# A change to a kernel

A Trainium2 kernel in raw Bass. Each change is traced through the code before it is run; then its result is given, and at the end why.

## The inputs

From the reference program:

~~~python
kernel_name = 'mk_seq_preln_d1_jaxref_r8_d4a0fb'
~~~

The reference program's inputs, by name, type and shape:

~~~text
L0_attn_x: float32 [2, 1024, 128]
L0_attn_Wq: float32 [512, 128]
L0_attn_Wk: float32 [512, 128]
L0_attn_Wv: float32 [1024, 128]
L0_attn_Wg: float32 [1024, 128]
L0_attn_Wo: float32 [128, 1024]
L0_attn_gn_weight: float32 [1024]
L0_attn_gn_bias: float32 [1024]
L0_ffn_centroids: float32 [8, 128]
L0_ffn_ln_g: float32 [8, 128]
L0_ffn_ln_b: float32 [8, 128]
L0_ffn_W1: float32 [8, 128, 512]
L0_ffn_b1: float32 [8, 512]
L0_ffn_W2: float32 [8, 512, 128]
L0_ffn_b2: float32 [8, 128]
~~~

## The kernel

This version passes the check below. Parts that the changes do not touch are left out, as marked.

~~~python
from contextlib import ExitStack
import numpy as np
import concourse.bass as bass
from concourse import mybir
F32 = mybir.dt.float32
F32R = mybir.dt.float32r
I32 = mybir.dt.int32
U32 = mybir.dt.uint32
ALU = mybir.AluOpType
ACT = mybir.ActivationFunctionType
AX = mybir.AxisListType
ds = bass.ds
P = 128
B, T, HID = 2, 1024, 128
H, D, V = 8, 64, 128
NC = T // P
HP = H // 2
E, F = 8, 512
FC = F // P
EPS = 1e-5
NTOK = B * T
NT = NTOK // P
SLOTS = NT + E - 1
RING = 4
LOADS = 8
ROW = 2 * HID + 8
ROWS = E * NTOK + (SLOTS - NT) * P
_at = 0
def _col(n):
    global _at
    _at += n
    return slice(_at - n, _at)
C_ID = _col(P)
C_COS = _col(NC * D)
C_SIN = _col(NC * D)
C_GV = _col(H)
C_EPS = _col(H)
C_GCV = _col(HP * V)
C_MASK = _col(H * P)
C_TRI = _col(P)
C_SLOT = _col(SLOTS)
C_SLOT_ROW = _col(SLOTS)
C_BASE = _col(E)
C_FIRST = _col(E)
C_STEP = _col(E * NT)
C_TOK = _col(NT)
C_ONES = _col(P)
C_ALL = _at
def constants():
# ... lines 50 to 54 left out
    cos = np.concatenate([np.cos(ang), np.cos(ang)], 1)
    sin = np.concatenate([-np.sin(ang), np.sin(ang)], 1)
    c[:, C_COS] = cos.reshape(NC, P, D).transpose(1, 0, 2).reshape(P, -1)
    c[:, C_SIN] = sin.reshape(NC, P, D).transpose(1, 0, 2).reshape(P, -1)
    gamma = 1.0 - 2.0 ** (-5.0 - np.arange(H, dtype=np.float64))
    c[:, C_GV] = gamma[None, :] ** (P - i)[:, None]
    c[:, C_EPS] = D * EPS * gamma[None, :] ** (-2.0 * i)[:, None]
    for half in range(2):
        c[half * D:(half + 1) * D, C_GCV] = np.repeat(gamma[half::2] ** P, V)
    causal = (i[None, :] >= i[:, None]).astype(np.float64)
    order = [2 * p + half for half in range(2) for p in range(HP)]
    c[:, C_MASK] = (causal[:, None, :] * gamma[order][None, :, None] ** -i[:, None, None].astype(np.float64)).reshape(P, -1)
    c[:, C_TRI] = i[:, None] < i[None, :]
    c[:, C_SLOT] = np.arange(SLOTS)
    c[:, C_SLOT_ROW] = P * np.arange(SLOTS)
# ... lines 70 to 76 left out
def preln_retention_moe_kernel(nc, x_in, wqkvg_in, wo_in, gn_in, cen_in, lng_in, lnb_in,
                               w1_in, b1_in, w2_in, b2_in, const_in, out):
    ctx = ExitStack()
    with ctx:
        def sb(name, shape, dt=F32):
            return ctx.enter_context(nc.sbuf_tensor(name, shape, dt))
        def sem(name):
            return ctx.enter_context(nc.semaphore(name))
        bucket = nc.dram_tensor("bucket", (ROWS, ROW), F32, kind="Internal").ap()
        cst = sb("cst", [P, C_ALL])
# ... lines 87 to 99 left out
        xn = sb("xn", [P, B, HID])
        xT_hi = sb("xT_hi", [P, B, P], F32R)
        xT_lo = sb("xT_lo", [P, B, P], F32R)
        rot = sb("rot", [P, 4, 512])
        rot_sin = sb("rot_sin", [P, 2, 512])
        kg = sb("kg", [P, B, 512])
        v_sb = sb("v_sb", [P, B, H * V])
        qkT = sb("qkT", [P, 4, 512])
        prob = sb("prob", [P, B, 2, 512])
        state = sb("state", [P, B, HP * V])
# ... lines 110 to 128 left out
        ve_u, rs_u, mean_u, nb_u = [small[:, 158 + 16 * k:174 + 16 * k].rearrange("p (b h) -> p b h", b=B) for k in range(4)]
        tmp_u = [small[:, 222 + 8 * k:230 + 8 * k] for k in range(3)]
        bankA, bankB, bankC, bankD = [ctx.enter_context(nc.psum_tensor(f"bank{c}", [P, 512], F32)) for c in "ABCD"]
        ring = [bankA, bankD, bankB, bankC]
        bankU = [[ctx.enter_context(nc.psum_tensor(f"bankU{b}{par}", [P, 512], F32)) for par in range(2)] for b in range(B)]
        route = sb("route", [P, 128])
        best, first = [route[:, 2 * k:2 * k + 2] for k in range(2)]
        eq, chosen, before, placed = [route[:, 16 + 16 * k:32 + 16 * k].rearrange("p (b e) -> p b e", b=B) for k in range(4)]
# ... lines 137 to 148 left out
        resid = sgf[:, 1536:2048].rearrange("p (r n) -> p r n", r=RING)
        exT = sgf[:, 2048:2048 + 2 * P].rearrange("p (a t) -> p a t", a=2)
        hidT = sgf[:, 2560:3584].rearrange("p (a c t) -> p a c t", a=2, c=FC)
        w1_cur = sb("w1_cur", [P, 2, F])
        w2_cur = sb("w2_cur", [P, RING, F])
        b1_cur = sb("b1_cur", [P, RING, FC])
        ident = cst[:, C_ID]
        cos_t = cst[:, C_COS].rearrange("p (n d) -> p n d", d=D)
        sin_t = cst[:, C_SIN].rearrange("p (n d) -> p n d", d=D)
        mask_t = cst[:, C_MASK].rearrange("p (a n) -> p a n", a=2)
        x_in_sem = [sem(f"x_in_sem{i}") for i in range(2)]
        id_in = sem("id_in")
        c_in = [sem(f"c_in{i}") for i in range(2)]
        w_in = [sem(f"w_in{i}") for i in range(3)]
        small_in = sem("small_in")
        wo_in_sem = sem("wo_in_sem")
# ... lines 165 to 172 left out
        qk_mm, rot_mul, rot_add = sem("qk_mm"), sem("rot_mul"), sem("rot_add")
        v_mm, v_done = sem("v_mm"), sem("v_done")
        qkT_mm, qkT_done = sem("qkT_mm"), sem("qkT_done")
        sc_mm, sc_done = sem("sc_mm"), sem("sc_done")
        u_mm, u_var, u_rstd, z_done = sem("u_mm"), sem("u_var"), sem("u_rstd"), sem("z_done")
        kg_done, decayed, st_mm, st_done = sem("kg_done"), sem("decayed"), sem("st_mm"), sem("st_done")
        zT_mm, za_done, y_done, y_dve = sem("zT_mm"), sem("za_done"), sem("y_done"), sem("y_dve")
        wo_mm, x2_done = sem("wo_mm"), sem("x2_done")
        z_var, z_rstd, z_nb, z2_done, rn_done, rs_done = (sem(n) for n in ("z_var", "z_rstd", "z_nb", "z2_done", "rn_done", "rs_done"))
# ... lines 182 to 198 left out
        def _(sp):
            def load_experts():
                sp.dma_start(w1[:, :], w1_in).then_inc(w1_in_sem, 16)
                sp.dma_start(w2[:, :, :, :], w2_in).then_inc(w2_in_sem, 16)
                sp.dma_start(b1[:, :], b1_in).then_inc(b_in[0], 16)
                sp.dma_start(b2_rep[:, :], b2_in.partition_broadcast(P)).then_inc(b_in[1], 16)
            x_rows = x_in.rearrange("b (n p) d -> p b n d", p=P)
            for b in range(B):
                sp.dma_start(x_all[:, b, 0:2, :], x_rows[:, b, 0:2, :]).then_inc(x_in_sem[0], 16)
            sp.dma_start(cst[:, C_ID], const_in[:, C_ID]).then_inc(id_in, 16)
            for i in range(3):
                sp.dma_start(w_raw[:, 1024 * i:1024 * i + 1024], wqkvg_in[:, 1024 * i:1024 * i + 1024]).then_inc(w_in[i], 16)
            sp.dma_start(cst[:, P:C_GCV.start], const_in[:, P:C_GCV.start]).then_inc(c_in[0], 16)
            for b in range(B):
                sp.dma_start(x_all[:, b, 2:NC, :], x_rows[:, b, 2:NC, :]).then_inc(x_in_sem[1], 16)
            sp.dma_start(cst[:, C_GCV.start:C_ALL], const_in[:, C_GCV.start:C_ALL]).then_inc(c_in[1], 16)
            sp.dma_start(gn[:, :, :], gn_in).then_inc(small_in, 16)
            sp.dma_start(cen[:, :], cen_in).then_inc(small_in, 16)
            sp.dma_start(lng[:, :], lng_in).then_inc(small_in, 16)
            sp.dma_start(lnb[:, :], lnb_in).then_inc(small_in, 16)
            sp.dma_start(wo[:, :, :], wo_in).then_inc(wo_in_sem, 16)
            sp.wait_ge(filled, 1)
            blocks = bucket[0:E * NTOK, :].rearrange("(e n p r) c -> p e n (r c)", e=E, n=NC, p=P)
            fill_row = fill[:, :].unsqueeze(1)
            for n in range(NC):
                if n == 2:
                    load_experts()
                sp.dma_start(blocks[:, :, n, :], fill_row.broadcast_to([P, E, 2 * ROW])).then_inc(fill_in[n], 16)
            sp.dma_start(bucket[E * NTOK:ROWS, :].rearrange("(k p) c -> p k c", p=P),
                         fill_row[:, :, 0:ROW].broadcast_to([P, SLOTS - NT, ROW])).then_inc(fill_in[NC - 1], 16)
# ... lines 229 to 237 left out
        def _(pool):
            chain = {"base": 0, "n": 0}
            def link(ins):
                chain["n"] += 1
                ins.then_inc(pool_chain, 1)
                pool.wait_ge(pool_chain, chain["base"] + chain["n"])
# ... lines 244 to 249 left out
            def rstd(out_ap, in_ap):
                return pool.tensor_tensor(out_ap, in_ap, half_row[:, 0:in_ap.shape[1]], ALU.pow)
            def rstd_heads(n, b):
                pool.wait_ge(u_var, 2 * n + b + 1)
                link(rstd(rs_u[:, b, :], ve_u[:, b, :]))
                pool.tensor_tensor(nb_u[:, b, :], mean_u[:, b, :], rs_u[:, b, :], ALU.mult).then_inc(u_rstd, 1)
            def decay_state(n, b):
                pool.wait_ge(u_mm, 2 * n + b + 1)
                pool.tensor_tensor(state[:, b, :], state[:, b, :], cst[:, C_GCV], ALU.mult).then_inc(decayed, 1)
            def rotate(n, i):
                pool.wait_ge(rot_mul, 4 * n + i + 1)
                pool.tensor_tensor(rot[:, i, :], rot[:, i, :], rot_sin[:, i % 2, :], ALU.add).then_inc(rot_add, 1)
            def gate(n, j):
                pool.wait_ge(za_done, 4 * n + j + 1)
                y = yT[:, 2 * j:2 * j + 2, :].rearrange("p h n -> p (h n)")
                pool.tensor_tensor(y, y, sg[:, ds(n % 2, 1), 2 * j:2 * j + 2, :].rearrange("p a h n -> p (a h n)"),
                                   ALU.mult).then_inc(y_done, 1)
            def weigh_keys(n, b):
                pool.wait_ge(rot_add, 4 * n + 2 * b + 2)
                pool.tensor_tensor(kg[:, b, :].rearrange("p (h d) -> p h d", h=H),
                                   rot[:, 2 * b + 1, :].rearrange("p (h d) -> p h d", h=H),
                                   cst[:, C_GV].unsqueeze(2).broadcast_to([P, H, D]), ALU.mult).then_inc(kg_done, 1)
            def name_rows(n):
                pool.tensor_copy(rows[:, :, 2 * HID:2 * HID + 1].rearrange("p b c -> p (b c)").bitcast(U32),
                                 cst[:, C_TOK][:, ds(n * B, B)]).then_inc(id_done, 1)
            def rows_ready(n):
                pool.wait_ge(to_row_done, n + 1)
                pool.wait_ge(rn_done, n + 1)
                pool.wait_ge(rs_done, n + 1)
                pool.wait_ge(id_done, n + 1)
            def to_bucket():
                for b in range(B):
                    pool.indirect_dma_start(out=bucket, in_=rows[:, b, :], in_offset=None,
                                            out_offset=bass.IndirectOffsetOnAxis(ap=to_row[:, b:b + 1], axis=0),
                                            bounds_check=last_row, oob_is_err=False).then_inc(pay_out[b], 16)
            def step(n, prev2, prev, cur, next1, next2):
                if prev:
                    gate(n - 1, 0)
                    if cur:
                        gate(n - 1, 1)
                if next1:
                    for i in range(4):
                        rotate(n + 1, i)
                if prev:
                    gate(n - 1, 2)
                    if cur:
                        gate(n - 1, 3)
                if prev2:
                    rows_ready(n - 2)
                if cur:
                    rstd_heads(n, 0)
                if prev2:
                    to_bucket()
                if cur:
                    if prev and next1:
                        decay_state(n, 0)
                        decay_state(n, 1)
                    rstd_heads(n, 1)
                if prev:
                    pool.wait_ge(z_var, n)
                    rstd(rs_z, tmp_z[2]).then_inc(z_rstd, 1)
                    pool.wait_ge(z_rstd, 2 * n - 1)
                    link(pool.tensor_tensor(pool_z, rs_z, rs_z, ALU.mult))
                    link(pool.tensor_tensor(pool_z, pool_z, var_z, ALU.mult))
                    link(pool.tensor_tensor(pool_z, pool_z, eps_x[:, 0:B], ALU.add))
                    rstd(rs2_z, pool_z).then_inc(z_rstd, 1)
                    if prev2:
                        for b in range(B):
                            pool.wait_ge(pay_out[b], 16 * n - 16)
                    name_rows(n - 1)
                    pool.wait_ge(z2_done, n)
                    pool.tensor_tensor(rows[:, :, 0:HID], x2[:, :, :], z2[:, :, :], ALU.add).then_inc(rs_done, 1)
                if next2:
                    for b in range(B):
                        pool.wait_ge(st_mm, 2 * n + b + 1)
                        weigh_keys(n + 1, b)
            def rstd_x(i, c):
                pool.wait_ge(x_var, i + 1)
                link(rstd(rs_x[:, c], ve_x[:, c]))
                pool.tensor_tensor(nb_x[:, c], mean_x[:, c], rs_x[:, c], ALU.mult).then_inc(x_nb, 1)
            rstd_x(0, slice(0, 2 * B))
            for i in range(4):
                rotate(0, i)
            for b in range(B):
                weigh_keys(0, b)
            rstd_x(1, slice(2 * B, NT))
            step(0, False, False, True, True, True)
            step(1, False, True, True, True, True)
# ... lines 338 to 373 left out
            def x_high(n):
                act.wait_ge(xT_mm, n + 1)
                act.activation(xT_hi[:, :, :].rearrange("p b t -> p (b t)"), bankU[0][1][:, 0:B * P], ACT.Copy).then_inc(xT_hi_done, 1)
            def normalise_heads(n, b):
                act.wait_ge(u_rstd, 2 * n + b + 1)
                for h in range(H):
                    a = act.activation(z[:, b, h * V:(h + 1) * V], bankU[b][h % 2][:, (h // 2) * V:(h // 2 + 1) * V], ACT.Identity,
                                       scale=rs_u[:, b, h:h + 1], bias=nb_u[:, b, h:h + 1])
                a.then_inc(z_done, 1)
            def open_gate(n, prev2):
                for j in range(4):
                    act.wait_ge(g_mm, 4 * n + j + 1)
                    if prev2:
                        act.wait_ge(y_done, 4 * n - 7 + j)
                    act.activation(sg[:, ds(n % 2, 1), 2 * j:2 * j + 2, :].rearrange("p a h n -> p (a h n)"),
                                   ring[j][:, :], ACT.Silu).then_inc(sg_done, 1)
            def weigh_heads(n, j):
                act.wait_ge(zT_mm, 4 * n + 1 + j)
                for h in (2 * j, 2 * j + 1):
                    a = act.activation(yT[:, h, :], bankU[j // 2][j % 2][:, (h % 2) * 256:(h % 2) * 256 + 256], ACT.Identity,
                                       scale=gn[:, 0, h:h + 1], bias=gn[:, 1, h:h + 1])
                a.then_inc(za_done, 1)
            def copy_z2(n, bank):
                act.wait_ge(z2T_mm, n + 1)
                act.activation(z2T[:, :, :].rearrange("p b t -> p (b t)"), bank[:, 0:B * P], ACT.Copy).then_inc(z2T_done, 1)
            def copy_logits(n, bank):
                act.wait_ge(lg_mm, n + 1)
                act.activation(logit[:, :, :].rearrange("p b e -> p (b e)"), bank[:, 256:256 + B * E], ACT.Copy).then_inc(lg_done, 1)
            def copy_v(n):
                for i in range(4):
                    act.wait_ge(v_mm, 4 * n + i + 1)
                    act.activation(v_sb[:, i // 2, 512 * (i % 2):512 * (i % 2) + 512], ring[i][:, :], ACT.Copy).then_inc(v_done, 1)
            def copy_qk(n):
                for i in range(4):
                    act.wait_ge(qkT_mm, 4 * n + i + 1)
                    act.activation(qkT[:, i, :], ring[i][:, :], ACT.Copy).then_inc(qkT_done, 1)
            def step(n, prev2, prev, cur, next1, next2):
                if prev:
                    for j in range(4):
                        weigh_heads(n - 1, j)
                        if j == 1 and not cur:
                            copy_logits(n - 2, bankB)
                if next1:
                    open_gate(n + 1, prev)
                if next2:
                    normalise_x(n + 2)
                if cur:
                    normalise_heads(n, 0)
                if next1:
                    copy_v(n + 1)
                if prev and next1:
                    copy_z2(n - 1, bankU[0][0])
                if next2:
                    x_high(n + 2)
                if next1:
                    copy_qk(n + 1)
                if prev and next1:
                    copy_logits(n - 1, bankU[0][0])
                if cur:
                    normalise_heads(n, 1)
                if not next1:
                    copy_z2(n - 1, bankB)
                if not cur:
                    copy_logits(n - 1, bankB)
# ... lines 438 to 476 left out
        def _(pe):
            def split3(out_ap, l_hi, l_lo, r_hi, r_lo):
                pe.matmul(out_ap, l_hi, r_hi, start=True, stop=False)
                pe.matmul(out_ap, l_hi, r_lo, start=False, stop=False)
                return pe.matmul(out_ap, l_lo, r_hi, start=False, stop=True)
            def x_turn(n):
                pe.wait_ge(xn_done, n + 1)
                for b in range(B):
                    mm = pe.transpose(bankU[0][1][:, b * P:(b + 1) * P], xn[:, b, :], ident)
                mm.then_inc(xT_mm, 1)
            def project_qk(n, free, values):
                pe.wait_ge(xT_lo_done, n + 1)
                for i in range(4):
                    pe.wait_ge(free, values[i])
                    s = slice(1024 + 512 * (i % 2), 1536 + 512 * (i % 2))
                    split3(ring[i][:, :], xT_hi[:, i // 2, :], xT_lo[:, i // 2, :], w_hi[:, s], w_lo[:, s]).then_inc(qk_mm, 1)
# ... lines 493 to 504 left out
            def project_v(n, prev2, prev):
                for i in range(4):
                    if not prev:
                        pe.wait_ge(rot_mul, 4 * n + i + 1)
                    elif i == 0:
                        if prev2:
                            pe.wait_ge(x2_done, n - 1)
                        else:
                            pe.wait_ge(sg_done, 4 * n + 1)
                    elif i >= 2:
                        pe.wait_ge(st_done, 2 * n - 3 + i)
                    else:
                        pe.wait_ge(sg_done, 4 * n + 2)
                    s = slice(2048 + 512 * (i % 2), 2560 + 512 * (i % 2))
                    split3(ring[i][:, :], xT_hi[:, i // 2, :], xT_lo[:, i // 2, :], w_hi[:, s], w_lo[:, s]).then_inc(v_mm, 1)
            def turn_z(n, logits_read, has_x):
                pe.wait_ge(z_done, 2 * n + 2)
                for j in range(4):
# ... lines 523 to 526 left out
                    for h in (2 * j, 2 * j + 1):
                        for b in range(B):
                            c = (h % 2) * 256 + b * P
                            mm = pe.transpose(bankU[j // 2][j % 2][:, c:c + P], z[:, b, h * V:(h + 1) * V], ident)
                    mm.then_inc(zT_mm, 1)
            def turn_qk(n):
                for i in range(4):
                    pe.wait_ge(rot_add, 4 * n + i + 1)
                    pe.wait_ge(v_done, 4 * n + i + 1)
                    for p in range(HP):
                        mm = pe.transpose(ring[i][:, p * P:(p + 1) * P], rot[:, i, p * P:(p + 1) * P], ident)
                    mm.then_inc(qkT_mm, 1)
            def rank_tokens(n, bank):
                pe.wait_ge(chosen_done, n + 1)
                o = bank[:, 0:B * E]
                pe.matmul(o, cst[:, C_TRI], chosen.rearrange("p b e -> p (b e)"), start=True, stop=False)
                pe.matmul(o, cst[:, C_ONES], before.rearrange("p b e -> p (b e)"), start=False, stop=True).then_inc(rank_mm, 1)
            def scores(n, b):
                pe.wait_ge(qkT_done, 4 * n + 2 * b + 2)
                for h in range(H):
                    par, p = h % 2, h // 2
                    q = qkT[par * D:(par + 1) * D, 2 * b, p * P:(p + 1) * P]
                    k = qkT[par * D:(par + 1) * D, 2 * b + 1, p * P:(p + 1) * P]
                    mm = pe.matmul(ring[2 * b + par][:, p * P:(p + 1) * P], k, q, start=True, stop=True)
                    if h >= H - 2:
                        mm.then_inc(sc_mm, 1)
            def project_out_pair(n, j):
                if j % 2 == 0:
                    pe.wait_ge(y_done, 4 * n + j // 2 + 1)
                else:
                    pe.wait_ge(y_dve, j // 2 + 1)
                for h in (2 * j, 2 * j + 1):
                    for b in range(B):
                        mm = pe.matmul([bankC, bankU[0][0]][b][:, 0:HID], yT[:, h, b * P:(b + 1) * P], wo[:, h, :],
                                       start=(h == 0), stop=(h == H - 1))
                return mm
# ... lines 563 to 569 left out
            def retain(n, b, prev):
# ... lines 571 to 580 left out
                for p in range(HP):
                    for par in range(2):
                        h = 2 * p + par
                        mm = pe.matmul(bankU[b][par][:, p * V:(p + 1) * V], prob[:, b, par, p * P:(p + 1) * P],
                                       v_sb[:, b, h * V:(h + 1) * V], start=not prev, stop=True, skip_group_check=True)
                mm.then_inc(u_mm, 1)
            def update_state(n, b):
                pe.wait_ge(kg_done, 2 * n + b + 1)
                pe.wait_ge(sg_done, 4 * n + 7 + b)
                for h in range(H):
                    par, p = h % 2, h // 2
                    mm = pe.matmul([bankB, bankC][b][par * D:(par + 1) * D, p * V:(p + 1) * V],
                                   kg[:, b, h * D:(h + 1) * D], v_sb[:, b, h * V:(h + 1) * V], start=True, stop=True)
                mm.then_inc(st_mm, 1)
            def turn_z2(n, bank):
                pe.wait_ge(z2_done, n + 1)
                for b in range(B):
                    mm = pe.transpose(bank[:, b * P:(b + 1) * P], z2[:, b, :], ident)
                mm.then_inc(z2T_mm, 1)
            def logits(n, bank):
                pe.wait_ge(z2T_done, n + 1)
                for b in range(B):
                    mm = pe.matmul(bank[:, 256 + b * E:256 + (b + 1) * E], z2T[:, b, :], cen[:, :], start=True, stop=True)
                mm.then_inc(lg_mm, 1)
            def step(n, prev2, prev, cur, next1, next2):
                if cur:
                    scores(n, 0)
                    scores(n, 1)
# ... lines 609 to 635 left out
                if prev and cur:
                    if next1:
                        pe.wait_ge(sg_done, 4 * n + 5)
                    else:
                        pe.wait_ge(sc_done, 4 * n + 1)
                    project_out(n - 1)
                if not cur:
                    project_out_pair(n - 1, 2)
                    project_out_pair(n - 1, 3).then_inc(wo_mm, 1)
                if next1:
                    update_state(n, 0)
                    update_state(n, 1)
                    project_v(n + 1, prev, True)
                    if prev:
                        pe.wait_ge(z_done, 2 * n + 1)
# ... lines 651 to 659 left out
                    pe.wait_ge(z_done, 2 * n + 1)
                    x_turn(n + 2)
                if next1:
                    turn_qk(n + 1)
                if next1 and prev:
                    logits(n - 1, bankU[0][0])
            pe.wait_ge(id_in, 16)
            x_turn(0)
            pe.wait_ge(w_lo_done, 1)
# ... lines 669 to 671 left out
            pe.wait_ge(w_lo_done, 3)
            project_v(0, False, False)
            x_turn(1)
            turn_qk(0)
            step(0, False, False, True, True, True)
            pe.wait_ge(c_in[1], 16)
            pe.wait_ge(small_in, 64)
            pe.wait_ge(wo_in_sem, 16)
            step(1, False, True, True, True, True)
            with pe.Fori(2, NC - 2) as n:
                step(n, True, True, True, True, True)
            step(NC - 2, True, True, True, True, False)
            step(NC - 1, True, True, True, False, False)
            step(NC, True, True, False, False, False)
            pe.wait_ge(x2_done, NC)
            rank_tokens(NC - 1, bankA)
            for i, a in enumerate((before, chosen)):
                mm = pe.matmul(bankC[:, 0:E], cst[:, C_ONES], a[:, B - 1, :], start=(i == 0), stop=(i == 1))
            mm.then_inc(totals_mm, 1)
            pe.wait_ge(rank_read, NC)
            def turn_rows(k):
                pe.wait_ge(e_in[k % LOADS], 16 * (k // LOADS + 1))
                if k >= 2:
                    pe.wait_ge(exT_done, k - 1)
                pe.transpose([bankA, bankB][k % 2][:, 0:P], erow[:, k % LOADS, HID:2 * HID], ident).then_inc(ezT_mm, 1)
# ... lines 697 to 728 left out
        def _(eng):
            chain = {"base": 0, "n": 0}
            def link(ins):
                chain["n"] += 1
                ins.then_inc(dve, 1)
                eng.wait_ge(dve, chain["base"] + chain["n"])
            def merge_stats(st, mean, tmp):
                eng.tensor_tensor(tmp[0], st[:, :, 1], st[:, :, 4], ALU.subtract)
                eng.tensor_tensor(tmp[1], st[:, :, 2], st[:, :, 5], ALU.add)
                link(eng.tensor_tensor(tmp[2], st[:, :, 1], st[:, :, 4], ALU.add))
                eng.tensor_scalar(mean, tmp[2], -0.5, None, ALU.mult)
                link(eng.tensor_tensor(tmp[0], tmp[0], tmp[0], ALU.mult))
                link(eng.scalar_tensor_tensor(out=tmp[1], in0=tmp[0], scalar=P / 4.0, in1=tmp[1], op0=ALU.mult, op1=ALU.add))
            def x_low(n):
                eng.wait_ge(xT_hi_done, n + 1)
                eng.tensor_tensor(xT_lo[:, :, :].rearrange("p b t -> p (b t)"), bankU[0][1][:, 0:B * P],
                                  xT_hi[:, :, :].rearrange("p b t -> p (b t)").bitcast(F32), ALU.subtract).then_inc(xT_lo_done, 1)
            def rotate(n, i, prev):
                eng.wait_ge(qk_mm, 4 * n + i + 1)
                src = ring[i][:, :].rearrange("p (h d) -> p h d", h=H)
                cos = cos_t[:, ds(n, 1), :].broadcast_to([P, H, D])
                if i % 2 and prev:
                    eng.wait_ge(kg_done, 2 * n - 1 + i // 2)
                eng.tensor_tensor(rot[:, i, :].rearrange("p (h d) -> p h d", h=H), src, cos, ALU.mult)
                if i >= 2:
                    eng.wait_ge(rot_add, 4 * n + i - 1)
                swapped = ring[i][:, :].rearrange("p (h s d) -> p h s d", h=H, s=2)[:, :, ::-1, :]
                sin = sin_t[:, ds(n, 1), :].rearrange("p a (s d) -> p a s d", s=2).broadcast_to([P, H, 2, D // 2])
                eng.tensor_tensor(rot_sin[:, i % 2, :].rearrange("p (h s d) -> p h s d", h=H, s=2), swapped, sin,
                                  ALU.mult).then_inc(rot_mul, 1)
            def head_stats(n, b):
                eng.wait_ge(u_mm, 2 * n + b + 1)
                for h in range(H):
                    ins = eng.bn_stats(st_u[:, b, h, :], bankU[b][h % 2][:, (h // 2) * V:(h // 2 + 1) * V])
                link(ins)
                merge_stats(st_u[:, b, :, :], mean_u[:, b, :], tmp_u)
                eng.scalar_tensor_tensor(out=ve_u[:, b, :], in0=tmp_u[1], scalar=1.0 / V, in1=cst[:, C_EPS],
                                         op0=ALU.mult, op1=ALU.add).then_inc(u_var, 1)
            def gate(n, j):
                eng.wait_ge(za_done, 4 * n + j + 1)
                y = yT[:, 2 * j:2 * j + 2, :].rearrange("p h n -> p (h n)")
                eng.tensor_tensor(y, y, sg[:, n % 2, 2 * j:2 * j + 2, :].rearrange("p h n -> p (h n)"), ALU.mult).then_inc(y_dve, 1)
            def state_add(n, b, has_prev):
                eng.wait_ge(st_mm, 2 * n + b + 1)
                bank = [bankB, bankC][b]
                if has_prev:
                    eng.wait_ge(decayed, 2 * n - 2 + b + 1)
                    ins = eng.tensor_tensor(state[:, b, :], bank[:, :], state[:, b, :], ALU.add)
                else:
                    ins = eng.tensor_copy(state[:, b, :], bank[:, :])
                ins.then_inc(st_done, 1)
            def per_token(ap, n):
                return ap.unsqueeze(2).broadcast_to([P, B, n])
            def place_tokens(n, bank):
                eng.wait_ge(rank_mm, n + 1)
                eng.tensor_tensor(placed, bank[:, 0:B * E].rearrange("p (b e) -> p b e", b=B), chosen,
                                  ALU.mult).then_inc(rank_read, 1)
                eng.wait_ge(rank_read, n + 1)
                with nc.allow_low_precision(reason="a sum of whole numbers below 2 ** 24, one of them not zero"):
                    eng.tensor_reduce(to_row[:, :], placed, AX.X, ALU.add).then_inc(to_row_done, 1)
# ... lines 789 to 798 left out
            def step(n, prev2, prev, cur, next1, next2):
                if cur:
                    for i in range(4):
                        eng.wait_ge(sc_mm, 4 * n + i + 1)
                        eng.tensor_tensor(prob[:, i // 2, i % 2, :], ring[i][:, :], mask_t[:, i % 2, :], ALU.mult).then_inc(sc_done, 1)
                if not cur:
                    gate(n - 1, 1)
                if prev2:
                    choose(n - 2)
                if not cur:
                    gate(n - 1, 3)
                if next1:
                    for i in range(4):
                        rotate(n + 1, i, True)
                if prev2 and (next1 or not cur):
                    place_tokens(n - 2, bankA)
                if cur:
                    head_stats(n, 0)
                    head_stats(n, 1)
                if cur and not next1:
                    place_tokens(n - 2, bankC)
                if prev:
                    eng.wait_ge(wo_mm, n)
                    if cur:
                        eng.tensor_tensor(x2[:, :, :], x_all[:, :, ds(n - 1, 1), :].rearrange("p b a d -> p b (a d)"),
                                          bankA[:, 0:B * HID].rearrange("p (b d) -> p b d", b=B), ALU.add).then_inc(x2_done, 1)
                    else:
                        for b in range(B):
                            ins = eng.tensor_tensor(x2[:, b, :], x_all[:, b, n - 1, :], [bankC, bankU[0][0]][b][:, 0:HID], ALU.add)
                        ins.then_inc(x2_done, 1)
                    eng.wait_ge(x2_done, n)
                    for b in range(B):
                        ins = eng.bn_stats(st_z[:, b, :], x2[:, b, :])
                    link(ins)
                    merge_stats(st_z, mean_z, tmp_z)
                    eng.tensor_scalar(var_z, tmp_z[1], 1.0 / P, None, ALU.mult)
                    eng.tensor_scalar(tmp_z[2], tmp_z[1], 1.0 / P, EPS, ALU.mult, ALU.add).then_inc(z_var, 1)
                if next1:
                    state_add(n, 0, prev)
                    state_add(n, 1, prev)
                if prev:
                    eng.wait_ge(z_rstd, 2 * n - 1)
                    for b in range(B):
                        ins = eng.tensor_scalar(z2[:, b, :], x2[:, b, :], mean_z[:, b:b + 1], rs_z[:, b:b + 1], ALU.add, ALU.mult)
                    ins.then_inc(z2_done, 1)
                    eng.wait_ge(z2_done, n)
                    if prev2:
                        for b in range(B):
                            eng.wait_ge(pay_out[b], 16 * n - 16)
                    eng.wait_ge(z_rstd, 2 * n)
                    for b in range(B):
                        ins = eng.tensor_scalar(rows[:, b, HID:2 * HID], z2[:, b, :], rs2_z[:, b:b + 1], None, ALU.mult)
                    ins.then_inc(rn_done, 1)
                if next2:
                    x_low(n + 2)
            def x_stats(i, n0, n1):
                eng.wait_ge(x_in_sem[i], 16 * B)
                for n in range(n0, n1):
                    for b in range(B):
                        ins = eng.bn_stats(st_x[:, n * B + b, :], x_all[:, b, n, :])
                link(ins)
                c = slice(n0 * B, n1 * B)
                merge_stats(st_x[:, c, :], mean_x[:, c], [t[:, c] for t in tmp_x])
                eng.tensor_scalar(ve_x[:, c], tmp_x[1][:, c], 1.0 / P, EPS, ALU.mult, ALU.add).then_inc(x_var, 1)
# ... lines 863 to 868 left out
                eng.tensor_tensor(w_lo[:, s], w_raw[:, s], w_hi[:, s].bitcast(F32), ALU.subtract).then_inc(w_lo_done, 1)
                if i == 0:
                    x_low(0)
            eng.wait_ge(c_in[0], 16)
            eng.wait_ge(c_in[1], 16)
            eng.tensor_copy(before[:, 1, :], cst[:, C_BASE])
            for i in range(4):
                rotate(0, i, False)
            x_stats(1, 2, NC)
            x_low(1)
            step(0, False, False, True, True, True)
            step(1, False, True, True, True, True)
            links = 4 + 2 * 4 + 6
            base = chain["n"]
            with eng.Fori(2, NC - 2) as n:
                chain.update(base=(n - 2) * links + base, n=0)
                step(n, True, True, True, True, True)
                assert chain["n"] == links, chain["n"]
# ... lines 887 to 929 left out
            def finish(k):
                eng.wait_ge(y_mm, k + 1)
                eng.wait_ge(resid_done, k + 1)
                if k >= RING:
                    eng.wait_ge(e_out[k % RING], 16 * (k // RING))
                eng.tensor_tensor(eout[:, k % RING, :], bankU[1][k % 2][:, 0:HID], resid[:, k % RING, :], ALU.add).then_inc(eo_done, 1)
# ... lines 936 to 945 left out
def kernel(L0_attn_x, L0_attn_Wq, L0_attn_Wk, L0_attn_Wv, L0_attn_Wg, L0_attn_Wo, L0_attn_gn_weight, L0_attn_gn_bias,
# ... lines 947 to 949 left out
    def a(v):
        return np.asarray(v)
# ... lines 952 to 967 left out
    args = [nc.dram_tensor(f"in_{n}", v.shape, mybir.dt.from_np(v.dtype), kind="ExternalInput").ap() for n, v in ins.items()]
    out = nc.dram_tensor("out", (B, T, HID), F32, kind="ExternalOutput").ap()
# ... lines 970 to 973 left out
~~~

## The check

Each version is built for the chip and then run in the instruction-level simulator with its race detector on. The run must end, and the outputs must be finite and agree with the reference within bounds. A version can fail by a data race, a semaphore race, a deadlock, NaN or inf, wrong values, a read of memory that it has not written, or a refusal by the build. The simulator fills memory that was never written with NaN and refuses most reads of bytes that still belong to an earlier tile.

## Change 1, to the kernel above

~~~diff
--- before.py
+++ after.py
@@ -33,10 +33,10 @@
 C_ID = _col(P)
 C_COS = _col(NC * D)
 C_SIN = _col(NC * D)
-C_GV = _col(H)
-C_EPS = _col(H)
-C_GCV = _col(HP * V)
-C_MASK = _col(H * P)
+C_EPS = _col(NC * H)
+C_KCOS = _col(NC * H * D // 2)
+C_KSIN = _col(NC * H * D)
+C_MASK = _col(P)
 C_TRI = _col(P)
 C_SLOT = _col(SLOTS)
 C_SLOT_ROW = _col(SLOTS)
@@ -57,13 +57,13 @@
     c[:, C_COS] = cos.reshape(NC, P, D).transpose(1, 0, 2).reshape(P, -1)
     c[:, C_SIN] = sin.reshape(NC, P, D).transpose(1, 0, 2).reshape(P, -1)
     gamma = 1.0 - 2.0 ** (-5.0 - np.arange(H, dtype=np.float64))
-    c[:, C_GV] = gamma[None, :] ** (P - i)[:, None]
-    c[:, C_EPS] = D * EPS * gamma[None, :] ** (-2.0 * i)[:, None]
-    for half in range(2):
-        c[half * D:(half + 1) * D, C_GCV] = np.repeat(gamma[half::2] ** P, V)
-    causal = (i[None, :] >= i[:, None]).astype(np.float64)
-    order = [2 * p + half for half in range(2) for p in range(HP)]
-    c[:, C_MASK] = (causal[:, None, :] * gamma[order][None, :, None] ** -i[:, None, None].astype(np.float64)).reshape(P, -1)
+    t = np.arange(T, dtype=np.float64) - T // 2
+    rise = (gamma[None, :] ** -t[:, None]).reshape(NC, P, H).transpose(1, 0, 2)
+    c[:, C_EPS] = (D * EPS * rise * rise).reshape(P, -1)
+    for cols, table in ((C_KCOS, cos[:, 0:D // 2]), (C_KSIN, sin)):
+        table = table.astype(np.float64).reshape(NC, P, 1, -1).transpose(1, 0, 2, 3)
+        c[:, cols] = (rise[:, :, :, None] * table).reshape(P, -1)
+    c[:, C_MASK] = i[None, :] >= i[:, None]
     c[:, C_TRI] = i[:, None] < i[None, :]
     c[:, C_SLOT] = np.arange(SLOTS)
     c[:, C_SLOT_ROW] = P * np.arange(SLOTS)
@@ -100,9 +100,9 @@
         xn = sb("xn", [P, B, HID])
         xT_hi = sb("xT_hi", [P, B, P], F32R)
         xT_lo = sb("xT_lo", [P, B, P], F32R)
-        rot = sb("rot", [P, 4, 512])
+        rot_q = sb("rot_q", [P, B, 512])
+        rot_k = sb("rot_k", [P, 2, B, 512])
         rot_sin = sb("rot_sin", [P, 2, 512])
-        kg = sb("kg", [P, B, 512])
         v_sb = sb("v_sb", [P, B, H * V])
         qkT = sb("qkT", [P, 4, 512])
         prob = sb("prob", [P, B, 2, 512])
@@ -149,15 +149,25 @@
         resid = sgf[:, 1536:2048].rearrange("p (r n) -> p r n", r=RING)
         exT = sgf[:, 2048:2048 + 2 * P].rearrange("p (a t) -> p a t", a=2)
         hidT = sgf[:, 2560:3584].rearrange("p (a c t) -> p a c t", a=2, c=FC)
-        w1_cur = sb("w1_cur", [P, 2, F])
-        w2_cur = sb("w2_cur", [P, RING, F])
+        w1_cur = qkT[:, 0:2, :]
+        w2_cur = v_sb[:, :, :].rearrange("p b (r n) -> p (b r) n", n=F)
         b1_cur = sb("b1_cur", [P, RING, FC])
         ident = cst[:, C_ID]
         cos_t = cst[:, C_COS].rearrange("p (n d) -> p n d", d=D)
         sin_t = cst[:, C_SIN].rearrange("p (n d) -> p n d", d=D)
-        mask_t = cst[:, C_MASK].rearrange("p (a n) -> p a n", a=2)
+        kcos_t = cst[:, C_KCOS].rearrange("p (n h d) -> p n h d", n=NC, h=H)
+        ksin_t = cst[:, C_KSIN].rearrange("p (n m) -> p n m", n=NC)
+        eps_t = cst[:, C_EPS].rearrange("p (n h) -> p n h", n=NC)
+        mask_t = cst[:, C_MASK].unsqueeze(1).broadcast_to([P, HP, P])
+        def rotated(n, i):
+            if i % 2 == 0:
+                return rot_q[:, i // 2, :]
+            return rot_k[:, ds(n % 2, 1), i // 2, :].rearrange("p a m -> p (a m)")
+        def rotated_at(odd, i):
+            return rot_k[:, odd, i // 2, :] if i % 2 else rot_q[:, i // 2, :]
         x_in_sem = [sem(f"x_in_sem{i}") for i in range(2)]
         id_in = sem("id_in")
+        k_in = [sem(f"k_in{i}") for i in range(2)]
         c_in = [sem(f"c_in{i}") for i in range(2)]
         w_in = [sem(f"w_in{i}") for i in range(3)]
         small_in = sem("small_in")
@@ -175,7 +185,7 @@
         qkT_mm, qkT_done = sem("qkT_mm"), sem("qkT_done")
         sc_mm, sc_done = sem("sc_mm"), sem("sc_done")
         u_mm, u_var, u_rstd, z_done = sem("u_mm"), sem("u_var"), sem("u_rstd"), sem("z_done")
-        kg_done, decayed, st_mm, st_done = sem("kg_done"), sem("decayed"), sem("st_mm"), sem("st_done")
+        st_mm, st_done = sem("st_mm"), sem("st_done")
         zT_mm, za_done, y_done, y_dve = sem("zT_mm"), sem("za_done"), sem("y_done"), sem("y_dve")
         wo_mm, x2_done = sem("wo_mm"), sem("x2_done")
         z_var, z_rstd, z_nb, z2_done, rn_done, rs_done = (sem(n) for n in ("z_var", "z_rstd", "z_nb", "z2_done", "rn_done", "rs_done"))
@@ -202,21 +212,29 @@
                 sp.dma_start(w2[:, :, :, :], w2_in).then_inc(w2_in_sem, 16)
                 sp.dma_start(b1[:, :], b1_in).then_inc(b_in[0], 16)
                 sp.dma_start(b2_rep[:, :], b2_in.partition_broadcast(P)).then_inc(b_in[1], 16)
+            def load_keys_table(n0, n1, done):
+                for cols in (C_KCOS, C_KSIN):
+                    w = (cols.stop - cols.start) // NC
+                    s = slice(cols.start + n0 * w, cols.start + n1 * w)
+                    sp.dma_start(cst[:, s], const_in[:, s]).then_inc(done, 16)
             x_rows = x_in.rearrange("b (n p) d -> p b n d", p=P)
             for b in range(B):
                 sp.dma_start(x_all[:, b, 0:2, :], x_rows[:, b, 0:2, :]).then_inc(x_in_sem[0], 16)
             sp.dma_start(cst[:, C_ID], const_in[:, C_ID]).then_inc(id_in, 16)
             for i in range(3):
                 sp.dma_start(w_raw[:, 1024 * i:1024 * i + 1024], wqkvg_in[:, 1024 * i:1024 * i + 1024]).then_inc(w_in[i], 16)
-            sp.dma_start(cst[:, P:C_GCV.start], const_in[:, P:C_GCV.start]).then_inc(c_in[0], 16)
+            sp.dma_start(cst[:, P:C_KCOS.start], const_in[:, P:C_KCOS.start]).then_inc(c_in[0], 16)
+            load_keys_table(0, 1, c_in[0])
             for b in range(B):
                 sp.dma_start(x_all[:, b, 2:NC, :], x_rows[:, b, 2:NC, :]).then_inc(x_in_sem[1], 16)
-            sp.dma_start(cst[:, C_GCV.start:C_ALL], const_in[:, C_GCV.start:C_ALL]).then_inc(c_in[1], 16)
+            sp.dma_start(cst[:, C_MASK.start:C_ALL], const_in[:, C_MASK.start:C_ALL]).then_inc(c_in[1], 16)
             sp.dma_start(gn[:, :, :], gn_in).then_inc(small_in, 16)
             sp.dma_start(cen[:, :], cen_in).then_inc(small_in, 16)
             sp.dma_start(lng[:, :], lng_in).then_inc(small_in, 16)
             sp.dma_start(lnb[:, :], lnb_in).then_inc(small_in, 16)
             sp.dma_start(wo[:, :, :], wo_in).then_inc(wo_in_sem, 16)
+            load_keys_table(1, 2, k_in[0])
+            load_keys_table(2, NC, k_in[1])
             sp.wait_ge(filled, 1)
             blocks = bucket[0:E * NTOK, :].rearrange("(e n p r) c -> p e n (r c)", e=E, n=NC, p=P)
             fill_row = fill[:, :].unsqueeze(1)
@@ -253,22 +271,14 @@
                 pool.wait_ge(u_var, 2 * n + b + 1)
                 link(rstd(rs_u[:, b, :], ve_u[:, b, :]))
                 pool.tensor_tensor(nb_u[:, b, :], mean_u[:, b, :], rs_u[:, b, :], ALU.mult).then_inc(u_rstd, 1)
-            def decay_state(n, b):
-                pool.wait_ge(u_mm, 2 * n + b + 1)
-                pool.tensor_tensor(state[:, b, :], state[:, b, :], cst[:, C_GCV], ALU.mult).then_inc(decayed, 1)
             def rotate(n, i):
                 pool.wait_ge(rot_mul, 4 * n + i + 1)
-                pool.tensor_tensor(rot[:, i, :], rot[:, i, :], rot_sin[:, i % 2, :], ALU.add).then_inc(rot_add, 1)
+                pool.tensor_tensor(rotated(n, i), rotated(n, i), rot_sin[:, i % 2, :], ALU.add).then_inc(rot_add, 1)
             def gate(n, j):
                 pool.wait_ge(za_done, 4 * n + j + 1)
                 y = yT[:, 2 * j:2 * j + 2, :].rearrange("p h n -> p (h n)")
                 pool.tensor_tensor(y, y, sg[:, ds(n % 2, 1), 2 * j:2 * j + 2, :].rearrange("p a h n -> p (a h n)"),
                                    ALU.mult).then_inc(y_done, 1)
-            def weigh_keys(n, b):
-                pool.wait_ge(rot_add, 4 * n + 2 * b + 2)
-                pool.tensor_tensor(kg[:, b, :].rearrange("p (h d) -> p h d", h=H),
-                                   rot[:, 2 * b + 1, :].rearrange("p (h d) -> p h d", h=H),
-                                   cst[:, C_GV].unsqueeze(2).broadcast_to([P, H, D]), ALU.mult).then_inc(kg_done, 1)
             def name_rows(n):
                 pool.tensor_copy(rows[:, :, 2 * HID:2 * HID + 1].rearrange("p b c -> p (b c)").bitcast(U32),
                                  cst[:, C_TOK][:, ds(n * B, B)]).then_inc(id_done, 1)
@@ -301,9 +311,6 @@
                 if prev2:
                     to_bucket()
                 if cur:
-                    if prev and next1:
-                        decay_state(n, 0)
-                        decay_state(n, 1)
                     rstd_heads(n, 1)
                 if prev:
                     pool.wait_ge(z_var, n)
@@ -319,10 +326,6 @@
                     name_rows(n - 1)
                     pool.wait_ge(z2_done, n)
                     pool.tensor_tensor(rows[:, :, 0:HID], x2[:, :, :], z2[:, :, :], ALU.add).then_inc(rs_done, 1)
-                if next2:
-                    for b in range(B):
-                        pool.wait_ge(st_mm, 2 * n + b + 1)
-                        weigh_keys(n + 1, b)
             def rstd_x(i, c):
                 pool.wait_ge(x_var, i + 1)
                 link(rstd(rs_x[:, c], ve_x[:, c]))
@@ -330,8 +333,6 @@
             rstd_x(0, slice(0, 2 * B))
             for i in range(4):
                 rotate(0, i)
-            for b in range(B):
-                weigh_keys(0, b)
             rstd_x(1, slice(2 * B, NT))
             step(0, False, False, True, True, True)
             step(1, False, True, True, True, True)
@@ -529,12 +530,12 @@
                             c = (h % 2) * 256 + b * P
                             mm = pe.transpose(bankU[j // 2][j % 2][:, c:c + P], z[:, b, h * V:(h + 1) * V], ident)
                     mm.then_inc(zT_mm, 1)
-            def turn_qk(n):
+            def turn_qk(n, odd):
                 for i in range(4):
                     pe.wait_ge(rot_add, 4 * n + i + 1)
                     pe.wait_ge(v_done, 4 * n + i + 1)
                     for p in range(HP):
-                        mm = pe.transpose(ring[i][:, p * P:(p + 1) * P], rot[:, i, p * P:(p + 1) * P], ident)
+                        mm = pe.transpose(ring[i][:, p * P:(p + 1) * P], rotated_at(odd, i)[:, p * P:(p + 1) * P], ident)
                     mm.then_inc(qkT_mm, 1)
             def rank_tokens(n, bank):
                 pe.wait_ge(chosen_done, n + 1)
@@ -584,13 +585,12 @@
                         mm = pe.matmul(bankU[b][par][:, p * V:(p + 1) * V], prob[:, b, par, p * P:(p + 1) * P],
                                        v_sb[:, b, h * V:(h + 1) * V], start=not prev, stop=True, skip_group_check=True)
                 mm.then_inc(u_mm, 1)
-            def update_state(n, b):
-                pe.wait_ge(kg_done, 2 * n + b + 1)
+            def update_state(n, b, odd):
                 pe.wait_ge(sg_done, 4 * n + 7 + b)
                 for h in range(H):
                     par, p = h % 2, h // 2
                     mm = pe.matmul([bankB, bankC][b][par * D:(par + 1) * D, p * V:(p + 1) * V],
-                                   kg[:, b, h * D:(h + 1) * D], v_sb[:, b, h * V:(h + 1) * V], start=True, stop=True)
+                                   rotated_at(odd, 2 * b + 1)[:, h * D:(h + 1) * D], v_sb[:, b, h * V:(h + 1) * V], start=True, stop=True)
                 mm.then_inc(st_mm, 1)
             def turn_z2(n, bank):
                 pe.wait_ge(z2_done, n + 1)
@@ -602,7 +602,7 @@
                 for b in range(B):
                     mm = pe.matmul(bank[:, 256 + b * E:256 + (b + 1) * E], z2T[:, b, :], cen[:, :], start=True, stop=True)
                 mm.then_inc(lg_mm, 1)
-            def step(n, prev2, prev, cur, next1, next2):
+            def step(n, odd, prev2, prev, cur, next1, next2):
                 if cur:
                     scores(n, 0)
                     scores(n, 1)
@@ -643,8 +643,8 @@
                     project_out_pair(n - 1, 2)
                     project_out_pair(n - 1, 3).then_inc(wo_mm, 1)
                 if next1:
-                    update_state(n, 0)
-                    update_state(n, 1)
+                    update_state(n, 0, odd)
+                    update_state(n, 1, odd)
                     project_v(n + 1, prev, True)
                     if prev:
                         pe.wait_ge(z_done, 2 * n + 1)
@@ -660,7 +660,7 @@
                     pe.wait_ge(z_done, 2 * n + 1)
                     x_turn(n + 2)
                 if next1:
-                    turn_qk(n + 1)
+                    turn_qk(n + 1, 1 - odd)
                 if next1 and prev:
                     logits(n - 1, bankU[0][0])
             pe.wait_ge(id_in, 16)
@@ -672,17 +672,18 @@
             pe.wait_ge(w_lo_done, 3)
             project_v(0, False, False)
             x_turn(1)
-            turn_qk(0)
-            step(0, False, False, True, True, True)
+            turn_qk(0, 0)
+            step(0, 0, False, False, True, True, True)
             pe.wait_ge(c_in[1], 16)
             pe.wait_ge(small_in, 64)
             pe.wait_ge(wo_in_sem, 16)
-            step(1, False, True, True, True, True)
-            with pe.Fori(2, NC - 2) as n:
-                step(n, True, True, True, True, True)
-            step(NC - 2, True, True, True, True, False)
-            step(NC - 1, True, True, True, False, False)
-            step(NC, True, True, False, False, False)
+            step(1, 1, False, True, True, True, True)
+            with pe.Fori(1, NC // 2 - 1) as m:
+                for odd in range(2):
+                    step(2 * m + odd, odd, True, True, True, True, True)
+            step(NC - 2, 0, True, True, True, True, False)
+            step(NC - 1, 1, True, True, True, False, False)
+            step(NC, 0, True, True, False, False, False)
             pe.wait_ge(x2_done, NC)
             rank_tokens(NC - 1, bankA)
             for i, a in enumerate((before, chosen)):
@@ -743,18 +744,20 @@
                 eng.wait_ge(xT_hi_done, n + 1)
                 eng.tensor_tensor(xT_lo[:, :, :].rearrange("p b t -> p (b t)"), bankU[0][1][:, 0:B * P],
                                   xT_hi[:, :, :].rearrange("p b t -> p (b t)").bitcast(F32), ALU.subtract).then_inc(xT_lo_done, 1)
-            def rotate(n, i, prev):
+            def rotate(n, i):
                 eng.wait_ge(qk_mm, 4 * n + i + 1)
-                src = ring[i][:, :].rearrange("p (h d) -> p h d", h=H)
-                cos = cos_t[:, ds(n, 1), :].broadcast_to([P, H, D])
-                if i % 2 and prev:
-                    eng.wait_ge(kg_done, 2 * n - 1 + i // 2)
-                eng.tensor_tensor(rot[:, i, :].rearrange("p (h d) -> p h d", h=H), src, cos, ALU.mult)
+                src = ring[i][:, :].rearrange("p (h s d) -> p h s d", h=H, s=2)
+                dst = rotated(n, i).rearrange("p (h s d) -> p h s d", h=H, s=2)
+                if i % 2:
+                    cos = kcos_t[:, ds(n, 1), :, :].rearrange("p a h d -> p (a h) d").unsqueeze(2).broadcast_to([P, H, 2, D // 2])
+                    sin = ksin_t[:, ds(n, 1), :].rearrange("p a (h s d) -> p (a h) s d", h=H, s=2)
+                else:
+                    cos = cos_t[:, ds(n, 1), :].rearrange("p a (s d) -> p a s d", s=2).broadcast_to([P, H, 2, D // 2])
+                    sin = sin_t[:, ds(n, 1), :].rearrange("p a (s d) -> p a s d", s=2).broadcast_to([P, H, 2, D // 2])
+                eng.tensor_tensor(dst, src, cos, ALU.mult)
                 if i >= 2:
                     eng.wait_ge(rot_add, 4 * n + i - 1)
-                swapped = ring[i][:, :].rearrange("p (h s d) -> p h s d", h=H, s=2)[:, :, ::-1, :]
-                sin = sin_t[:, ds(n, 1), :].rearrange("p a (s d) -> p a s d", s=2).broadcast_to([P, H, 2, D // 2])
-                eng.tensor_tensor(rot_sin[:, i % 2, :].rearrange("p (h s d) -> p h s d", h=H, s=2), swapped, sin,
+                eng.tensor_tensor(rot_sin[:, i % 2, :].rearrange("p (h s d) -> p h s d", h=H, s=2), src[:, :, ::-1, :], sin,
                                   ALU.mult).then_inc(rot_mul, 1)
             def head_stats(n, b):
                 eng.wait_ge(u_mm, 2 * n + b + 1)
@@ -762,7 +765,8 @@
                     ins = eng.bn_stats(st_u[:, b, h, :], bankU[b][h % 2][:, (h // 2) * V:(h // 2 + 1) * V])
                 link(ins)
                 merge_stats(st_u[:, b, :, :], mean_u[:, b, :], tmp_u)
-                eng.scalar_tensor_tensor(out=ve_u[:, b, :], in0=tmp_u[1], scalar=1.0 / V, in1=cst[:, C_EPS],
+                eng.scalar_tensor_tensor(out=ve_u[:, b, :], in0=tmp_u[1], scalar=1.0 / V,
+                                         in1=eps_t[:, ds(n, 1), :].rearrange("p a h -> p (a h)"),
                                          op0=ALU.mult, op1=ALU.add).then_inc(u_var, 1)
             def gate(n, j):
                 eng.wait_ge(za_done, 4 * n + j + 1)
@@ -772,7 +776,6 @@
                 eng.wait_ge(st_mm, 2 * n + b + 1)
                 bank = [bankB, bankC][b]
                 if has_prev:
-                    eng.wait_ge(decayed, 2 * n - 2 + b + 1)
                     ins = eng.tensor_tensor(state[:, b, :], bank[:, :], state[:, b, :], ALU.add)
                 else:
                     ins = eng.tensor_copy(state[:, b, :], bank[:, :])
@@ -800,7 +803,8 @@
                 if cur:
                     for i in range(4):
                         eng.wait_ge(sc_mm, 4 * n + i + 1)
-                        eng.tensor_tensor(prob[:, i // 2, i % 2, :], ring[i][:, :], mask_t[:, i % 2, :], ALU.mult).then_inc(sc_done, 1)
+                        eng.tensor_tensor(prob[:, i // 2, i % 2, :].rearrange("p (h n) -> p h n", h=HP),
+                                          ring[i][:, :].rearrange("p (h n) -> p h n", h=HP), mask_t, ALU.mult).then_inc(sc_done, 1)
                 if not cur:
                     gate(n - 1, 1)
                 if prev2:
@@ -809,7 +813,7 @@
                     gate(n - 1, 3)
                 if next1:
                     for i in range(4):
-                        rotate(n + 1, i, True)
+                        rotate(n + 1, i)
                 if prev2 and (next1 or not cur):
                     place_tokens(n - 2, bankA)
                 if cur:
@@ -869,14 +873,16 @@
                 eng.tensor_tensor(w_lo[:, s], w_raw[:, s], w_hi[:, s].bitcast(F32), ALU.subtract).then_inc(w_lo_done, 1)
                 if i == 0:
                     x_low(0)
-            eng.wait_ge(c_in[0], 16)
+            eng.wait_ge(c_in[0], 48)
             eng.wait_ge(c_in[1], 16)
             eng.tensor_copy(before[:, 1, :], cst[:, C_BASE])
             for i in range(4):
-                rotate(0, i, False)
+                rotate(0, i)
             x_stats(1, 2, NC)
             x_low(1)
+            eng.wait_ge(k_in[0], 32)
             step(0, False, False, True, True, True)
+            eng.wait_ge(k_in[1], 32)
             step(1, False, True, True, True, True)
             links = 4 + 2 * 4 + 6
             base = chain["n"]
~~~

### Trace

1. The diff, hunk by hunk.
- Columns: C_GV and C_GCV go. C_EPS is NC*H, C_KCOS 2048, C_KSIN 4096, C_MASK 128.
- `constants`: keys carry gamma^-t, with t measured from T//2; epsilon and mask follow.
- Buffers: `rot` and `kg` become `rot_q` and `rot_k[P,2,B,512]`. `w1_cur` and `w2_cur` become views of `qkT` and `v_sb`.
- Views `kcos_t`, `ksin_t`, `eps_t`, `mask_t`, helpers `rotated` and `rotated_at`, and semaphores `k_in`. `kg_done` and `decayed` go.
- SP: key tables load on c_in[0], k_in[0] and k_in[1].
- Pool: `decay_state` and `weigh_keys` go, and `rotate` uses the new buffers.
- PE: `turn_qk` and `update_state` take a parity, and the loop runs over pairs.
- DVE: `rotate`, `head_stats`, `state_add`, the mask multiply and the waits on table loads.

2. Does the algebra hold? The old output in a chunk was scaled by gamma^-i, with the state decayed by gamma^P. The new key j carries gamma^-t_j, so q_i·k_j is the true weight gamma^(t_i-t_j) times gamma^-t_i. The state needs no decay, because the factor is global. Head normalisation removes gamma^-t_i provided epsilon scales by gamma^-2t: `D * EPS * rise * rise` does. The mask becomes plain causal, keys on partitions and queries on columns, matching `i[None, :] >= i[:, None]`.

3. Could fp32 range fail? The smallest gamma is 0.96875, and t runs from -512 to 511. gamma^-511 is about e^16.2 = 1.1e7, with square about 1.2e14. The low end is about 9e-8, with square about 8e-15, giving an epsilon near 5e-18. All are normal fp32 values, and -0.5 powers of them are finite. Older state terms are relatively small beside newer ones, exactly as decay demands, so no new cancellation appears.

4. Table layout. `rise` is [P,NC,H]; with a table [P,NC,1,32] it gives 8*8*32 = 2048 columns, and with 64 it gives 4096. `kcos_t` splits as (n h d), d = 32, and `ksin_t` as (n m), m = 512. Sine remains [-sin, sin] against `src[:, :, ::-1, :]`. The mask is 4 broadcasts of 128, which is 512. The layouts agree. Whether an unprinted line of `constants` reuses `t` is not visible.

5. Are all constants loaded before reading? The first DMA covers P up to C_KCOS.start, hence COS, SIN, EPS. `load_keys_table(0, 1, c_in[0])` adds two DMAs, so c_in[0] totals 48, and DVE does `eng.wait_ge(c_in[0], 48)`. Chunk 1 is columns 256..511 of KCOS and 512..1023 of KSIN; k_in[0] totals 32 and is waited before step(0), whose rotate is n=1. Chunks 2..7 follow on k_in[1], waited to 32 before step(1), whose rotate is n=2. C_MASK onward is c_in[1]. The Trainium skill's DMA page warns that an intermediate value of a shared semaphore says nothing; every printed wait here is for the full total. Both new waits sit on loads issued before SP's `wait_ge(filled, 1)`, so they cannot form a cycle.

6. Does DVE overwrite keys that PE still reads? rotate(n+1) writes slot (n+1)%2, last read by update_state(n-1).
- n=1: rotate(2) writes slot 0. DVE's state_add(0) in step 0 waited st_mm 1 and 2, carried by the last matmuls of update_state(0).
- n=4: rotate(5) writes slot 1, and state_add(3) waited st_mm 7 and 8.
- n=6: rotate(7) follows state_add(5), waiting st_mm 11 and 12.
turn_qk of that chunk is earlier on PE, whose matmuls complete in program order. The removed kg_done wait is thus replaced.

7. And `rot_q`, or `rot_sin` from the previous trip? rotate(n+1) starts after `wait_ge(sc_mm, 4 * n + i + 1)` for all four i. scores(n) follow turn_qk(n), which waited rot_add to 4n+4. Thus PE's read of `rot_q` and Pool's reads of `rot_sin` are over. Within a trip, i >= 2 keeps its rot_add wait.

8. PE now reads rotated keys in update_state without kg_done. Its turn_qk(n) waited `rot_add, 4 * n + i + 1` for i=0..3 earlier on the same queue, so Pool's writes are visible. Output banks B and C remain guarded by sg_done 4n+7+b, since ring[2] and ring[3] are those banks.

9. Parity. Fori(1, 3) gives m=1,2 and n=2,3,4,5, the old range. update_state(5, 1) reads slot 1; turn_qk(6, 0) reads slot 0; step(6, 0) then turns chunk 7 from slot 1. Pool and DVE use n%2, the same slots, and the prologue turns chunk 0 from slot 0.

10. `state` without `decayed`: DVE's state_add(n) writes after st_mm 2n+b+1. update_state(n) comes after retain(n) on PE, assuming the unprinted middle of `step` keeps retain there, where old u_mm ordering also needed it. So PE has finished reading state. Between state_add(n-1) and state_add(n), the same DVE queue has many operations and waits whose producers depend on st_done through project_v, which waits st_done 2n-1 and 2n for chunk n.

11. Other orders carried by Pool's removed u_mm and st_mm waits: could `rs_u`/`nb_u` be overwritten early? Pool's gate(n-1, ...) waits za_done, which ACT raises after normalise_heads(n-1), the reader. `ve_u` and `mean_u` rewritten by DVE follow u_mm(n), behind turn_z(n-1), whose z_done wait follows u_rstd. Pool's `rows`, `x2` and `z2` accesses keep pay_out, z2_done and z_var. These hold.

12. Operand rules. DVE patterns have three free dimensions, as the old swapped-sine operation had. Only one input is PSUM. Pool touches only SBUF. Dynamic offsets move along the free dimension, and `ds(n % 2, 1)` already works for `sg`. The link count is unchanged: no removed operation was linked.

13. Aliases. `w1_cur` is [P,2,512] and `w2_cur` is [P,4,512], shape and dtype unchanged. Could fetching start while scores(7) or retain(7) still read? `fetch_weights` is left out. The slot's expert depends on counts from totals_mm, issued on PE after every attention matmul and completing in order, so expert-indexed fetching would follow those reads. The precise wait is unseen.

14. Space: cst grows by 4784 floats, 19136 bytes; the rotation buffers total 3072 floats before and after; aliases free 12288 bytes. Net growth is 6848 bytes per partition. The total cannot be formed, since many allocations are not printed.

15. Weighing: no printed line yields a fault. The riskiest new access is update_state reading `rot_k` directly across two slots; the st_mm waits in state_add close its overwrite, and rot_add in turn_qk closes its first read. Residual risk is SBUF space and the unseen fetch into the aliases. The forecast is a pass.

Verdict before the run: it passes the check (chance of passing: 83 in 100).

### Result

The version passed the check. It also gave the right result on a Trainium2 chip.

## Why change 1 passed

A near version failed with a data race:

~~~text
RaceCondition: Single-core race (core 0)
READ(cst) without proper synchronization with prior op WRITE(cst) that updates k_in to 16, but this READ only waited on k_in >= 0. The prior op is SDMA packets on HWDGE queue of SP (qSPDynamicHW) engines 0,1,2,3,4,5,6,7,8,9,10,11,12,13,14,15 (#17 on engine 0).
Prior Instruction I-69 :  SP DMACopy out=[dt.float32@cst_set+1728:[[7950, 128], [1, 1536]]] in=[dt.float32@in_constants_set+1728:[[7950, 128], [1, 1536]]] queue=qSPDynamicHW mode=Copy oob_is_err=True cce_op=AluOpType.bypass single_packet=False ant_dge_precooked=True  update:S[k_in]+=16
[cut]
~~~

From that version to this one:

~~~diff
--- before.py
+++ after.py
@@ -167,5 +167,6 @@
             return rot_k[:, odd, i // 2, :] if i % 2 else rot_q[:, i // 2, :]
         x_in_sem = [sem(f"x_in_sem{i}") for i in range(2)]
-        id_in, k_in = sem("id_in"), sem("k_in")
+        id_in = sem("id_in")
+        k_in = [sem(f"k_in{i}") for i in range(2)]
         c_in = [sem(f"c_in{i}") for i in range(2)]
         w_in = [sem(f"w_in{i}") for i in range(3)]
@@ -212,4 +213,9 @@
                 sp.dma_start(b1[:, :], b1_in).then_inc(b_in[0], 16)
                 sp.dma_start(b2_rep[:, :], b2_in.partition_broadcast(P)).then_inc(b_in[1], 16)
+            def load_keys_table(n0, n1, done):
+                for cols in (C_KCOS, C_KSIN):
+                    w = (cols.stop - cols.start) // NC
+                    s = slice(cols.start + n0 * w, cols.start + n1 * w)
+                    sp.dma_start(cst[:, s], const_in[:, s]).then_inc(done, 16)
             x_rows = x_in.rearrange("b (n p) d -> p b n d", p=P)
             for b in range(B):
@@ -219,7 +225,5 @@
                 sp.dma_start(w_raw[:, 1024 * i:1024 * i + 1024], wqkvg_in[:, 1024 * i:1024 * i + 1024]).then_inc(w_in[i], 16)
             sp.dma_start(cst[:, P:C_KCOS.start], const_in[:, P:C_KCOS.start]).then_inc(c_in[0], 16)
-            for cols in (C_KCOS, C_KSIN):
-                s = slice(cols.start, cols.start + (cols.stop - cols.start) // 4)
-                sp.dma_start(cst[:, s], const_in[:, s]).then_inc(c_in[0], 16)
+            load_keys_table(0, 1, c_in[0])
             for b in range(B):
                 sp.dma_start(x_all[:, b, 2:NC, :], x_rows[:, b, 2:NC, :]).then_inc(x_in_sem[1], 16)
@@ -230,7 +234,6 @@
             sp.dma_start(lnb[:, :], lnb_in).then_inc(small_in, 16)
             sp.dma_start(wo[:, :, :], wo_in).then_inc(wo_in_sem, 16)
-            for cols in (C_KCOS, C_KSIN):
-                s = slice(cols.start + (cols.stop - cols.start) // 4, cols.stop)
-                sp.dma_start(cst[:, s], const_in[:, s]).then_inc(k_in, 16)
+            load_keys_table(1, 2, k_in[0])
+            load_keys_table(2, NC, k_in[1])
             sp.wait_ge(filled, 1)
             blocks = bucket[0:E * NTOK, :].rearrange("(e n p r) c -> p e n (r c)", e=E, n=NC, p=P)
@@ -878,9 +881,10 @@
             x_stats(1, 2, NC)
             x_low(1)
+            eng.wait_ge(k_in[0], 32)
             step(0, False, False, True, True, True)
+            eng.wait_ge(k_in[1], 32)
             step(1, False, True, True, True, True)
             links = 4 + 2 * 4 + 6
             base = chain["n"]
-            eng.wait_ge(k_in, 32)
             with eng.Fori(2, NC - 2) as n:
                 chain.update(base=(n - 2) * links + base, n=0)
~~~

The fragile place is the first read of the key tables `C_KCOS` and `C_KSIN`, which arrive in parts. `rotate` runs one chunk ahead: `step(0)` rotates chunk 1 and `step(1)` rotates chunk 2. This version waits `k_in[0]` to 32 before `step(0)` and `k_in[1]` to 32 before `step(1)`. Each counter receives two loads of 16, so each wait asks for the full total.

The near version loaded the first quarter, chunks 0 and 1, on `c_in[0]` and the rest on `k_in`. It waited `k_in` only after `step(1)`, just before `Fori`. The message prints a write at column 1728, 1536 wide. `C_KCOS` starts at 128 + 512 + 512 + 64 = 1216, and chunk 2 starts 2 × 256 later, at 1728. The message calls the reader only a READ; likely it is the cosine multiply of `rotate(2)` in `step(1)`, which had waited for `k_in >= 0`.

The deciding rule is in the message: a read must wait for the DMA write it depends on. The Trainium skill's page "DMA: Bandwidth & Descriptors" adds that only the full increment shows that all data landed. What removes the fault is that the wait for chunks 2 to 7 now stands before `step(1)`. Loading chunk 1 and chunks 2 to 7 on separate counters keeps `step(0)` free to start before chunks 2 to 7 arrive.

The trace in hindsight. The forecast was right. Step 5 decided it: it matched each part of the table to its counter and to the step that first rotates that chunk, which is the match that the near version gets wrong. Step 15 named the reuse of `rot_k` as the riskiest access; steps 6 and 8 close that too. Steps 10, 11 and 13 rested partly on left-out lines: the place of `retain`, the order around `turn_z`, and the wait before `fetch_weights`. The pass settles the doubts about space, about `t` in `constants`, and about a race on the `w1_cur` and `w2_cur` aliases, for the simulated run. The chip run gave the right result as well, though it does not show which unseen wait orders the aliases.

To carry over. When a constant table is loaded in parts, find the first trip that reads each part, counting any run-ahead such as `rotate(n + 1)`, and check that a wait for that part's full semaphore total stands before that trip.
